# A change to a kernel

A Trainium2 kernel in Tile. Each change is traced through the code before it is run; then its result is given, and at the end why.

## The inputs

From the reference program:

~~~python
kernel_name = 'mk_gnn_resnorm_d1_gnn_r8_4d5555'
~~~

The reference program's inputs, by name, type and shape:

~~~text
x: float32 [12500, 128]
src: int32 [200000]
dst: int32 [200000]
edge_type_9: int32 [200000]
L0_gnn_W_msg: float32 [128, 128]
L0_gnn_b_msg: float32 [128]
L0_gnn_edge_embed: float32 [9, 128]
L0_gnn_W_ih: float32 [384, 128]
L0_gnn_W_hh: float32 [384, 128]
L0_gnn_b_ih: float32 [384]
L0_gnn_b_hh: float32 [384]
~~~

## The kernel

This version passes the check below. Lines that stand in the diff are not repeated here, as marked.

~~~python
import math
from contextlib import ExitStack
import numpy as np
import concourse.bass as bass
import concourse.tile as tile
from concourse import mybir
from concourse._compat import with_exitstack
F32 = mybir.dt.float32
F32R = mybir.dt.float32r
BF = mybir.dt.bfloat16
F16 = mybir.dt.float16
I32 = mybir.dt.int32
AF = mybir.ActivationFunctionType
OP = mybir.AluOpType
AX = mybir.AxisListType
PSUM = bass.MemoryType.PSUM
DRAM = bass.MemoryType.DRAM
N, E, H, NT = 12500, 200000, 128, 9
P = 128
NB = (N + P - 1) // P
CH = 256
NCHUNK = (N + CH - 1) // CH
ROWS = (E + P - 1) // P
FAR = 30000
# ... lines 25 to 83 stand in the diff
    c97 = [consts.tile([97, CH], F32R, name=f"c97_{i}") for i in range(2)]
# ... lines 85 to 90 stand in the diff
        wih = pool.tile([P, 3 * H], F32, name="wih")
        for a, b in ((0, 2), (1, 0), (2, 1)):
            S.dma_start(out=wih[:, a * H:(a + 1) * H], in_=W_ihT[:, b * H:(b + 1) * H])
        S.dma_start(out=whh, in_=W_hhT)
        bm = pool.tile([P, 1], F32, name="bm")
        S.dma_start(out=bm, in_=b_msgT)
        em = pool.tile([P, NT], F32, name="em")
        S.dma_start(out=em, in_=embT)
        bi = pool.tile([1, 2, 512], F32, name="bi")
        V.memset(bi, 0.0)
# ... lines 101 to 112 stand in the diff
        V.tensor_copy(r97, zero)
        V.tensor_copy(r97[:NT, :3 * H], pc[:NT, :3 * H])
        V.tensor_tensor(r97[32:32 + NT, :3 * H], pc[:NT, :3 * H], r97[:NT, :3 * H].bitcast(F32), op=OP.subtract)
        bs = pool.tile([1, 512], F32, name="bs")
        V.tensor_tensor(bs, bi[:, 0], bi[:, 1], op=OP.add)
        V.tensor_copy(r97[64:65], bs)
        V.tensor_tensor(r97[96:97], bs, r97[64:65].bitcast(F32), op=OP.subtract)
        V.memset(zero[64:65, :CH], 1.0)
# ... lines 121 to 154 stand in the diff
        nodes = min(CH, N - n0)
        nb = len(blocks)
# ... lines 157 to 299 stand in the diff
        with tc.tile_pool(name="gs", bufs=1) as gs, tc.tile_pool(name="gw", bufs=2) as gw, \
# ... lines 301 to 306 stand in the diff
            V.memset(ca[96:97], 1.0)
            with tc.For_i(0, ROWS) as i:
                ed = gw.tile([P, 3], I32, name="ed", tag="ed")
                S.dma_start(out=ed, in_=rec[bass.ds(i, 1)].rearrange("a e k -> (a e) k"))
                ef = gw.tile([P, 2], F32, name="ef", tag="ef")
                V.tensor_copy(ef[:, 0:1], ed[:, 0:1])
                V.tensor_scalar(ef[:, 1:2], ed[:, 2:3], 0.0, float(NT - 1), op0=OP.max, op1=OP.min)
                rows = gw.tile([P, H], F32, name="grow", tag="grow")
                G.indirect_dma_start(out=rows, out_offset=None, in_=x,
                                     in_offset=bass.IndirectOffsetOnAxis(ap=ed[:, 1:2], axis=0))
                eq = gw.tile([P, NT], F32, name="geq", tag="geq")
                V.tensor_scalar(eq, iota32[:, :NT], ef[:, 1:2], None, op0=OP.is_equal)
# ... lines 319 to 325 stand in the diff
                    p2 = gp.tile([P, 512], F32, name="p2", tag="p2")
                    T.matmul(p2[:NT, :w], eq, oh[:, :w], start=True, stop=True)
                    V.tensor_tensor(ca[:NT, k:k + w], ca[:NT, k:k + w], p2[:NT, :w], op=OP.add)
            V.tensor_copy(ca[32:32 + NT], ca[:NT])
# ... lines 330 to 336 stand in the diff
    nc = build(arrays)
    r = _run(nc, [arrays], core_ids=[0])
    return r.results[0]["out_0_dram"]
def lay_out(v):
    c = np.ascontiguousarray
    rec = np.zeros((EROWS * P, 3), np.int32)
    rec[:, 0] = FAR
    rec[:E, 0] = v["dst"]
    rec[:E, 1] = v["src"]
    rec[:E, 2] = v["edge_type_9"]
    dst = c(rec[:ROWS * P, 0])
    g = "L0_gnn_"
    return {f"in_{k}_dram": a for k, a in {
        "x": c(v["x"]),
        "xT": c(v["x"].T),
        "rec": rec.reshape(EROWS, P, 3),
        "dst_rows": dst.reshape(ROWS, P),
        "dst_first": c(dst[::P]),
        "slots": slot_table(),
        "W_msg": c(v[g + "W_msg"]),
        "b_msgT": c(v[g + "b_msg"].reshape(H, 1)),
        "embT": c(v[g + "edge_embed"].T),
        "W_ihT": c(v[g + "W_ih"].T),
        "W_hhT": c(v[g + "W_hh"].T),
        "b_ih": c(v[g + "b_ih"].reshape(1, 3 * H)),
        "b_hh": c(v[g + "b_hh"].reshape(1, 3 * H)),
    }.items()}
def build(arrays):
    import concourse.bacc as _bacc
    nc = _bacc.Bacc("TRN2", target_bir_lowering=False, num_devices=1)
    args = [nc.dram_tensor(k, a.shape, mybir.dt.from_np(a.dtype), kind="ExternalInput").ap() for k, a in arrays.items()]
    args.append(nc.dram_tensor("out_0_dram", (N, H), F32, kind="ExternalOutput").ap())
    with tile.TileContext(nc) as tc:
        body(tc, *args)
    return nc
~~~

## The check

Each version is built for the chip and then run in the instruction-level simulator with its race detector on. The run must end, and the outputs must be finite and agree with the reference within bounds. A version can fail by a data race, a semaphore race, a deadlock, NaN or inf, wrong values, a read of memory that it has not written, or a refusal by the build. The simulator fills memory that was never written with NaN and refuses most reads of bytes that still belong to an earlier tile. Tile gives a tile its slot at its first write; tiles of one tag take their slots in the order in which the code first writes them, while other ready work may be reordered; a deadlock over slots is found when the kernel is built.

## Change 1, to the kernel above

~~~diff
--- before.py
+++ after.py
@@ -25,59 +25,102 @@
 EPS = 1e-5
 Z = 5.0
 SEG = 20000
+DENSE = 3072
+COLS = 5
+DIRECT = 48
 def _mu(a, b):
     return E * (math.sqrt(b / N) - math.sqrt(a / N))
 def _up(m):
-    return m + Z * math.sqrt(m) + 4
+    return m + Z * math.sqrt(m) + Z * Z / 6
 def _dn(m):
-    return m - Z * math.sqrt(m) - 4
+    return m - Z * math.sqrt(m) - Z * Z / 6
+def _tiles(m):
+    return math.ceil(_up(m) / P)
 def plan_gather(n0):
+    last = n0 // CH * CH
+    while _tiles(_mu(last, N)) > P or _mu(last, N) > SEG:
+        last += CH
+    t = _tiles(_mu(last, N))
+    back = []
+    for i in range(t):
+        hi = N - 1
+        while hi > last and _up(_mu(hi, N)) <= P * i:
+            hi -= 1
+        lo = last
+        while lo < hi and _dn(_mu(lo + 1, N)) >= P * (i + 1):
+            lo += 1
+        back.append((None, E - P * (i + 1), lo, hi - lo + 1))
+    back.reverse()
     slots, s = [], n0
-    while s < N:
+    parts = math.ceil(_mu(n0, last) / SEG) or 1
+    size = _mu(n0, last) / parts
+    while s < last:
         e = s + 1
-        while e < N and _mu(s, e + 1) <= SEG:
+        while e < last and _mu(s, e + 1) <= size * 1.02:
             e += 1
-        tiles = math.ceil(_up(_mu(s, e)) / P)
-        for i in range(tiles):
+        for i in range(_tiles(_mu(s, e))):
             lo = s
             while lo < e - 1 and _up(_mu(s, lo + 1)) <= P * i:
                 lo += 1
             hi = e - 1
             while hi > lo and _dn(_mu(s, hi)) >= P * (i + 1):
                 hi -= 1
-            slots.append((s, i, lo, hi - lo + 1))
+            slots.append((s, P * i, lo, hi - lo + 1))
         s = e
-    return slots
-SLOTS = plan_gather(0)
-NG = (len(SLOTS) + P - 1) // P
-WMAX = max(w for _, _, _, w in SLOTS)
-EROWS = ROWS + max(i for _, i, _, _ in SLOTS) + 2
+    return back, slots
+def plan_dense(n0, n1):
+    best = {n0: (0.0, None)}
+    for n in range(n0, n1):
+        for w in range(1, min(COLS, n1 - n) + 1):
+            t = _tiles(_mu(n, n + w))
+            if w > 1 and t > 2:
+                break
+            cost = best[n][0] + t * (330 + w * 66)
+            if n + w not in best or cost < best[n + w][0]:
+                best[n + w] = cost, (n, w, t)
+    windows, n = [], n1
+    while n > n0:
+        windows.append(best[n][1])
+        n = windows[-1][0]
+    return windows[::-1]
+def batches(windows):
+    out = []
+    for w in windows:
+        if not out or sum(x[1] for x in out[-1]) + w[1] > COLS:
+            out.append([])
+        out[-1].append(w)
+    return out
+BACK, FORW = plan_gather(DENSE)
+WIN = [plan_dense(b * P, (b + 1) * P) for b in range(DENSE // P)]
+DSLOT = [(n, P * i, n, w) for b in WIN for n, w, t in b for i in range(t)]
+assert max(t for b in WIN for _, _, t in b) * P <= 2048
+NGF = (len(FORW) + P - 1) // P
+NGD = (len(DSLOT) + P - 1) // P
+WMAX = max(s[3] for s in BACK + FORW)
+EROWS = ROWS + max(s[1] for s in FORW + DSLOT) // P + 2
 def slot_table():
-    t = np.zeros((P, 3, NG), np.float32)
-    for k, (s, i, lo, w) in enumerate(SLOTS):
-        t[k % P, :, k // P] = s, P * i, lo
+    t = np.zeros((P, 3, 1 + NGF + NGD), np.float32)
+    for g0, slots in ((0, BACK), (1, FORW), (1 + NGF, DSLOT)):
+        for k, (s, off, lo, w) in enumerate(slots):
+            t[k % P, :, g0 + k // P] = s or 0, off, lo
     return t
 @with_exitstack
 def body(ctx, tc, x, xT, rec, dst_rows, dst_first, slots, W_msg, b_msgT, embT, W_ihT, W_hhT, b_ih, b_hh, out):
     nc = tc.nc
     V, A, T, G, S = nc.vector, nc.scalar, nc.tensor, nc.gpsimd, nc.sync
+    rec_flat = rec.rearrange("r e k -> (r e k)")
     consts = ctx.enter_context(tc.tile_pool(name="consts", bufs=1))
     dram = ctx.enter_context(tc.tile_pool(name="dram", bufs=1, space=DRAM))
     table = dram.tile([N, 3 * H], BF, name="table")
-    iota_i = consts.tile([P, 512], I32, name="iota_i")
-    G.iota(iota_i, pattern=[[1, 512]], base=0, channel_multiplier=0)
-    part_i = consts.tile([P, P], I32, name="part_i")
-    G.iota(part_i, pattern=[[1, P]], base=0, channel_multiplier=-1)
-    iota16 = consts.tile([P, 512], F16, name="iota16")
-    V.tensor_copy(iota16, iota_i)
-    iota32 = consts.tile([P, 512], F32, name="iota32")
-    V.tensor_copy(iota32, iota_i)
+    iota16 = consts.tile([P, NB * COLS], F16, name="iota16")
+    G.iota(iota16, pattern=[[1, NB * COLS]], base=0, channel_multiplier=0, allow_small_or_imprecise_dtypes=True)
+    iota32 = consts.tile([P, P], F32, name="iota32")
+    G.iota(iota32, pattern=[[1, P]], base=0, channel_multiplier=0, allow_small_or_imprecise_dtypes=True)
     ident = consts.tile([P, P], F32, name="ident")
-    V.tensor_scalar(ident, part_i, 0.0, None, op0=OP.is_equal)
-    mhalf = consts.tile([P, 2], F32, name="mhalf")
-    V.memset(mhalf, -0.5)
-    zrow = consts.tile([1, 512], BF, name="zrow")
-    V.memset(zrow, 0.0)
+    G.iota(ident, pattern=[[1, P]], base=0, channel_multiplier=-1, allow_small_or_imprecise_dtypes=True)
+    V.tensor_scalar(ident, ident, 0.0, None, op0=OP.is_equal)
+    zeros = consts.tile([P, 512], BF, name="zeros")
+    V.memset(zeros, 0.0)
     wfold = consts.tile([P, 3 * H], F32, name="wfold")
     whh = consts.tile([P, 3 * H], F32, name="whh")
     r97 = consts.tile([97, 512], F32R, name="r97")
@@ -85,6 +128,7 @@
     csum = consts.tile([NT, NCHUNK], F32, name="csum")
     ones9 = consts.tile([NT, 1], F32, name="ones9")
     V.memset(ones9, 1.0)
+    flag = consts.tile([1, 1], I32, name="flag")
     def weights(pool, ps):
         wm = pool.tile([P, H], F32, name="wm")
         S.dma_start(out=wm, in_=W_msg)
@@ -101,12 +145,12 @@
         for a, b in ((0, 2), (1, 0), (2, 1)):
             S.dma_start(out=bi[:, 0, a * H:(a + 1) * H], in_=b_ih[:, b * H:(b + 1) * H])
         S.dma_start(out=bi[:, 1, H:], in_=b_hh)
-        pf = ps.tile([P, 512], F32, name="acc", tag="acc")
+        pf = ps.tile([P, 512], F32, name="g", tag="g")
         T.matmul(pf[:, :3 * H], wm, wih, start=True, stop=True)
         V.tensor_copy(wfold, pf[:, :3 * H])
         emb = pool.tile([P, NT], F32, name="emb")
         V.tensor_scalar(emb, em, bm, None, op0=OP.add)
-        pc = ps.tile([P, 512], F32, name="acc", tag="acc")
+        pc = ps.tile([P, 512], F32, name="g", tag="g")
         T.matmul(pc[:NT, :3 * H], emb, wih, start=True, stop=True)
         zero = pool.tile([97, 512], F32, name="zero")
         V.memset(zero, 0.0)
@@ -121,34 +165,24 @@
         V.memset(zero[96:97, :CH], 1.0)
         for c in c97:
             V.tensor_copy(c, zero[:, :CH])
-    def build_table(pool, tmp):
-        step = 14
-        for c in range(0, NB, step):
-            nb = min(step, NB - c)
-            full = min(nb, N // P - c)
-            rest = N - (c + full) * P if full < nb else 0
-            xc = tmp.tile([P, step, H], F32, name="xc", tag="xc")
-            xp = pool.tile([P, step, 3, H], BF, name="xp", tag="xp")
-            rr = tmp.tile([P, step, H], F32, name="rr", tag="rr")
-            def move(n, p, f, b0):
-                rows = slice((c + b0) * P, (c + b0) * P + n * p)
-                f(xc[:p, b0:b0 + n], x[rows].rearrange("(b p) f -> p b f", p=p))
-            def store(n, p, b0):
-                rows = slice((c + b0) * P, (c + b0) * P + n * p)
-                S.dma_start(out=table[rows].rearrange("(b p) f -> p b f", p=p),
-                            in_=xp[:p, b0:b0 + n].rearrange("p b k f -> p b (k f)"))
-            move(full, P, lambda o, i: S.dma_start(out=o, in_=i), 0)
-            if rest:
-                move(1, rest, lambda o, i: S.dma_start(out=o, in_=i), full)
-            for p, b0, b1 in ((P, 0, full), (rest, full, nb)):
-                if p and b1 > b0:
-                    A.activation(xp[:p, b0:b1, 0], xc[:p, b0:b1], AF.Copy)
-                    V.tensor_tensor(rr[:p, b0:b1], xc[:p, b0:b1], xp[:p, b0:b1, 0], op=OP.subtract)
-                    A.activation(xp[:p, b0:b1, 1], rr[:p, b0:b1], AF.Copy)
-                    V.tensor_tensor(xp[:p, b0:b1, 2], rr[:p, b0:b1], xp[:p, b0:b1, 1], op=OP.subtract)
-            store(full, P, 0)
-            if rest:
-                store(1, rest, full)
+    def split(xp, tmp):
+        step = 7
+        full = N // P
+        V.memset(xp[:, full:], 0.0)
+        for c in list(range(0, full, step)) + [full]:
+            nb = min(step, full - c) or 1
+            p = P if c < full else N - full * P
+            rows = slice(c * P, c * P + nb * p)
+            xc = tmp.tile([P, step, H], F32, name="xc", tag="xc")[:p, :nb]
+            rr = tmp.tile([P, step, H], F32, name="rr", tag="rr")[:p, :nb]
+            part = [xp[:p, c:c + nb, k * H:(k + 1) * H] for k in range(3)]
+            S.dma_start(out=xc, in_=x[rows].rearrange("(b p) f -> p b f", p=p))
+            A.activation(part[0], xc, AF.Copy)
+            V.tensor_tensor(rr, xc, part[0], op=OP.subtract)
+            A.activation(part[1], rr, AF.Copy)
+            V.tensor_tensor(part[2], rr, part[1], op=OP.subtract)
+            S.dma_start(out=table[rows].rearrange("(b p) f -> p b f", p=p), in_=xp[:p, c:c + nb])
+            yield
     def gru(st, cc, cr, k, work, ps, tag):
         n0 = k * CH
         blocks = [(b, min(P, N - n0 - b * P)) for b in range(CH // P) if n0 + b * P < N]
@@ -157,143 +191,335 @@
         xt = work.tile([P, CH], F32, name="xt", tag="xt")
         S.dma_start(out=xt[:, :nodes], in_=xT[:, n0:n0 + nodes])
         xn = work.tile([P, nb, H], F32, name="xn", tag="xn")
-        if nodes % P:
-            V.memset(xn[:, nb - 1], 0.0)
-        for b, p in blocks:
-            S.dma_start(out=xn[:p, b], in_=x[n0 + b * P:n0 + b * P + p])
         rz = work.tile([P, nb, 2 * H], F32, name="rz", tag="rz")
         t = work.tile([P, nb, H], F32, name="t", tag="t")
         if nodes % P:
-            V.memset(rz[:, nb - 1], 0.0)
-            V.memset(t[:, nb - 1], 0.0)
+            for y in (xn, rz, t):
+                V.memset(y[:, nb - 1], 0.0)
+        for b, p in blocks:
+            S.dma_start(out=xn[:p, b], in_=x[n0 + b * P:n0 + b * P + p])
         for b, p in blocks:
             g = ps.tile([P, 512], F32, name="g", tag=tag)
             c = slice(b * P, b * P + p)
             T.matmul(g[:p], cc[:, c], cr, start=True, stop=False)
             T.matmul(g[:p, H:], xt[:, c], whh, start=False, stop=False)
+            yield 870
             T.matmul(g[:p, :3 * H], st[:, c], wfold, start=False, stop=True)
             A.activation(rz[:p, b], g[:p, H:3 * H], AF.Sigmoid)
             V.tensor_tensor(t[:p, b], rz[:p, b, :H], g[:p, 3 * H:], op=OP.mult)
             V.tensor_tensor(t[:p, b], t[:p, b], g[:p, :H], op=OP.add)
-        n = work.tile([P, nb, H], F32, name="n", tag="n")
-        A.activation(n, t, AF.Tanh)
+            yield 650
+        A.activation(t, t, AF.Tanh)
         d = work.tile([P, nb, H], F32, name="d", tag="d")
-        V.tensor_tensor(d, xn, n, op=OP.subtract)
+        V.tensor_tensor(d, xn, t, op=OP.subtract)
         V.tensor_tensor(d, d, rz[:, :, H:], op=OP.mult)
-        V.tensor_tensor(n, n, xn, op=OP.add)
-        V.tensor_tensor(d, d, n, op=OP.add)
+        V.tensor_tensor(t, t, xn, op=OP.add)
+        V.tensor_tensor(d, d, t, op=OP.add)
         st6 = work.tile([P, nb, 6], F32, name="st6", tag="st6")
         mv = work.tile([P, nb, 2], F32, name="mv", tag="mv")
         for b, p in blocks:
             V.bn_stats(st6[:, b], d[:, b])
             V.bn_aggr(mv[:, b], st6[:, b])
-        rs = work.tile([P, nb, 1], F32, name="rs", tag="rs")
-        V.tensor_scalar(rs, mv[:, :, 1:2], EPS, None, op0=OP.add)
-        G.tensor_tensor(rs, rs, mhalf[:, :nb, None], op=OP.pow)
-        y = work.tile([P, nb, H], F32, name="y", tag="y")
+        v = work.tile([P, 3, nb], F32, name="v", tag="v")
+        V.tensor_scalar(v[:, 0], mv[:, :, 1], EPS, None, op0=OP.add)
+        V.tensor_scalar(v[:, 1].bitcast(I32), v[:, 0].bitcast(I32), -0.5, float(0x5F3759DF), op0=OP.mult, op1=OP.add)
+        for _ in range(4):
+            V.tensor_tensor(v[:, 2], v[:, 1], v[:, 1], op=OP.mult)
+            V.scalar_tensor_tensor(v[:, 2], v[:, 2], -0.5, v[:, 0], op0=OP.mult, op1=OP.mult)
+            V.scalar_tensor_tensor(v[:, 1], v[:, 2], 1.5, v[:, 1], op0=OP.add, op1=OP.mult)
         for b, p in blocks:
-            V.tensor_scalar(y[:p, b], d[:p, b], mv[:p, b, 0:1], rs[:p, b], op0=OP.subtract, op1=OP.mult)
-            S.dma_start(out=out[n0 + b * P:n0 + b * P + p], in_=y[:p, b])
+            V.tensor_scalar(d[:p, b], d[:p, b], mv[:p, b, 0:1], v[:p, 1, b:b + 1], op0=OP.subtract, op1=OP.mult)
+            S.dma_start(out=out[n0 + b * P:n0 + b * P + p], in_=d[:p, b])
+        yield 0
     with ExitStack() as fast:
         def pool(name, bufs, **kw):
             return fast.enter_context(tc.tile_pool(name=name, bufs=bufs, **kw))
-        acc = pool("acc", 3, space=PSUM)
-        gps = pool("gps", 2, space=PSUM)
-        tps = pool("tps", 2, space=PSUM)
-        prep = pool("prep", 1)
-        tmp = pool("tmp", 2)
-        gath = pool("gath", 16)
+        hps = pool("hps", 2, space=PSUM)
+        pps = pool("pps", 2, space=PSUM)
+        acc = pool("acc", 2, space=PSUM)
+        gps = pool("gps", 1, space=PSUM)
+        tps = pool("tps", 1, space=PSUM)
+        keep = pool("keep", 1)
+        prep = pool("prep", 2)
+        tmp = pool("tmp", 1)
+        gath = pool("gath", 12)
         oneh = pool("oneh", 4)
         work = pool("work", 2)
-        first = prep.tile([P, ROWS], I32, name="first")
-        S.dma_start(out=first, in_=bass.AP(tensor=dst_first.tensor, offset=dst_first.offset, ap=[[0, P], [1, ROWS]]))
-        tab = prep.tile([P, 3, NG], F32, name="tab")
-        S.dma_start(out=tab, in_=slots)
-        srcs, rels, typs = [], [], []
-        def prepare(g):
-            below = tmp.tile([P, ROWS], BF, name="below", tag="below")
-            cnt = tmp.tile([P, 4], F32, name="cnt", tag="cnt")
+        xp = keep.tile([P, NB, 3 * H], BF, name="xp")
+        tab = keep.tile([P, 3, 1 + NGF + NGD], F32, name="tab")
+        first = keep.tile([P, ROWS], I32, name="first")
+        def fetch(g):
+            raw = tmp.tile([P, 3 * P], I32, name="raw", tag="raw", bufs=2)
+            if g == 0:
+                n = len(BACK)
+                S.dma_start(out=raw[:n], in_=rec_flat[3 * (E - n * P):3 * E].rearrange("(s e) -> s e", s=n))
+                return raw, n
+            below = tmp.tile([P, ROWS], mybir.dt.uint8, name="below", tag="below")
+            cnt = tmp.tile([P, 4], F32, name="cnt", tag="cnt", bufs=2)
             bnd = tab[:, 0, g:g + 1]
             V.tensor_scalar(below, first, bnd, 0.0, op0=OP.is_lt, op1=OP.add, accum_out=cnt[:, 0:1])
             V.tensor_scalar(cnt[:, 1:2], cnt[:, 0:1], -1.0, 0.0, op0=OP.add, op1=OP.max)
-            ridx = tmp.tile([P, 2], I32, name="ridx", tag="ridx")
+            ridx = tmp.tile([P, 2], I32, name="ridx", tag="ridx", bufs=2)
             V.tensor_copy(ridx[:, 0:1], cnt[:, 1:2])
-            row = tmp.tile([P, P], I32, name="row", tag="row")
+            row = tmp.tile([P, P], I32, name="row", tag="row", bufs=2)
             G.indirect_dma_start(out=row, out_offset=None, in_=dst_rows,
                                  in_offset=bass.IndirectOffsetOnAxis(ap=ridx[:, 0:1], axis=0))
             V.tensor_scalar(below[:, :P], row, bnd, 0.0, op0=OP.is_lt, op1=OP.add, accum_out=cnt[:, 2:3])
             V.scalar_tensor_tensor(cnt[:, 3:4], cnt[:, 1:2], float(P), cnt[:, 2:3], op0=OP.mult, op1=OP.add)
             V.tensor_tensor(ridx[:, 1:2], cnt[:, 3:4], tab[:, 1, g:g + 1], op=OP.add)
-            raw = tmp.tile([P, 3 * P], I32, name="raw", tag="raw")
             G.indirect_dma_start(out=raw, out_offset=None, in_=rec,
                                  in_offset=bass.IndirectOffsetOnAxis(ap=ridx[:, 1:2], axis=1))
+            return raw, P
+        def types(ty, n, tag):
+            eq = prep.tile([P, NT * P + P], BF, name="eq", tag=tag)
+            V.memset(eq[:, NT * n:], 0.0)
+            V.tensor_tensor(eq[:, :NT * n].rearrange("p (s t) -> p s t", t=NT),
+                            ty[:, :n, None].to_broadcast([P, n, NT]),
+                            iota32[:, None, :NT].to_broadcast([P, n, NT]), op=OP.is_equal)
+            return eq
+        def prepare_gather(g):
+            raw, n = fetch(g)
             r3 = raw.rearrange("p (e k) -> p k e", k=3)
-            pl = tmp.tile([P, 3, P], F32, name="pl", tag="pl")
-            V.tensor_scalar(pl[:, 0], r3[:, 0], tab[:, 2, g:g + 1], None, op0=OP.subtract)
-            A.activation(pl[:, 1], r3[:, 1], AF.Copy)
-            V.tensor_scalar(pl[:, 2], r3[:, 2], 0.0, float(NT - 1), op0=OP.max, op1=OP.min)
-            pt = tps.tile([P, 512], F32, name="pt", tag="pt")
-            for q in range(3):
-                T.transpose(pt[:, q * P:(q + 1) * P], pl[:, q], ident)
-            rel = prep.tile([P, P], F32, name=f"rel{g}")
-            A.activation(rel, pt[:, :P], AF.Copy)
-            src = prep.tile([P, P], I32, name=f"src{g}")
-            V.tensor_copy(src, pt[:, P:2 * P])
+            pl = tmp.tile([P, 4, P], F32, name="pl", tag="pl", bufs=2)
+            A.activation(pl[:n, 1], r3[:n, 1], AF.Copy)
+            V.tensor_scalar(pl[:n, 0], r3[:n, 0], tab[:n, 2, g:g + 1], None, op0=OP.subtract)
+            V.tensor_scalar(pl[:n, 2], r3[:n, 2], 0.0, float(NT - 1), op0=OP.max, op1=OP.min)
+            pt = tps.tile([P, 4, P], F32, name="pt", tag="pt")
+            for q in (1, 0, 2):
+                T.transpose(pt[:, q, :n], pl[:n, q], ident[:n, :n])
+            src = prep.tile([P, P], I32, name="src", tag="src")
+            V.tensor_copy(src[:, :n], pt[:, 1, :n])
+            rel = prep.tile([P, P], F32, name="rel", tag="rel")
+            A.activation(rel[:, :n], pt[:, 0, :n], AF.Copy)
             ty = tmp.tile([P, P], F32, name="ty", tag="ty")
-            A.activation(ty, pt[:, 2 * P:3 * P], AF.Copy)
-            eq = prep.tile([P, P, NT + 1], BF, name=f"eq{g}")
-            V.tensor_tensor(eq[:, :, :NT], ty[:, :, None].to_broadcast([P, P, NT]),
-                            iota32[:, None, :NT].to_broadcast([P, P, NT]), op=OP.is_equal)
-            srcs.append(src)
-            rels.append(rel)
-            typs.append(eq)
-        with tc.tile_pool(name="tab", bufs=2) as tp:
-            weights(tp, acc)
-            prepare(0)
-            build_table(tp, tp)
-            for g in range(1, NG):
-                prepare(g)
+            A.activation(ty[:, :n], pt[:, 2, :n], AF.Copy)
+            return src, rel, types(ty, n, "eqg")
+        def prepare_dense(q):
+            g = 1 + NGF + q
+            n = min(P, len(DSLOT) - q * P)
+            raw, _ = fetch(g)
+            r3 = raw.rearrange("p (e k) -> p k e", k=3)
+            pl = tmp.tile([P, 4, P], F32, name="pl", tag="pl", bufs=2)
+            bits = tmp.tile([P, 2, P], I32, name="bits", tag="bits")
+            V.tensor_scalar(bits[:, 0], r3[:, 1], P - 1, None, op0=OP.bitwise_and)
+            V.tensor_scalar(bits[:, 1], r3[:, 1], 7, None, op0=OP.arith_shift_right)
+            A.activation(pl[:, 0], bits[:, 0], AF.Copy)
+            V.tensor_scalar(pl[:, 2], r3[:, 0], tab[:, 2, g:g + 1], None, op0=OP.subtract)
+            V.scalar_tensor_tensor(pl[:, 1], pl[:, 2], float(NB), bits[:, 1], op0=OP.mult, op1=OP.add)
+            V.tensor_scalar(pl[:, 3], r3[:, 2], 0.0, float(NT - 1), op0=OP.max, op1=OP.min)
+            pt = tps.tile([P, 4, P], F32, name="pt", tag="pt")
+            for k in range(4):
+                T.transpose(pt[:, k], pl[:, k], ident)
+            ed = prep.tile([P, 4, P], F32, name="ed", tag="ed")
+            A.activation(ed, pt, AF.Copy)
+            eqw = prep.tile([P, P, COLS], BF, name="eqw", tag="eqw")
+            V.tensor_tensor(eqw, ed[:, 2, :, None].to_broadcast([P, P, COLS]),
+                            iota32[:, None, :COLS].to_broadcast([P, P, COLS]), op=OP.is_equal)
+            return ed, eqw, types(ed[:, 3], n, "eqd")
+        S.dma_start(out=tab, in_=slots)
+        S.dma_start(out=first, in_=bass.AP(tensor=dst_first.tensor, offset=dst_first.offset, ap=[[0, P], [1, ROWS]]))
         chunks, uses = {}, [0] * NCHUNK
-        for _, _, lo, w in SLOTS:
+        for _, _, lo, w in BACK + FORW:
             for k in range(lo // CH, (lo + w - 1) // CH + 1):
                 uses[k] += 1
+        queue = []
+        def drain(n):
+            while len(queue) > n:
+                for _ in queue.pop(0):
+                    pass
+        def counts(k, ps, at):
+            c = c97[k % 2]
+            V.tensor_scalar(c[:NT, at], ps, 0.0, 0.0, op0=OP.add, op1=OP.add, accum_out=csum[:, k:k + 1])
+            A.activation(c[32:32 + NT, at], ps, AF.Copy)
         def finish(k):
             ac = chunks.pop(k)
+            drain(1)
             st = work.tile([P, CH], F32, name="st", tag="st")
             A.activation(st, ac[:, :CH], AF.Copy)
-            c = c97[k % 2]
-            V.tensor_scalar(c[:NT], ac[:NT, CH:], 0.0, 0.0, op0=OP.add, op1=OP.add, accum_out=csum[:, k:k + 1])
-            A.activation(c[32:32 + NT], ac[:NT, CH:], AF.Copy)
-            gru(st, c, r97, k, work, gps, "g")
-        for s, (_, _, lo, w) in enumerate(SLOTS):
-            g, j = divmod(s, P)
+            counts(k, ac[:NT, CH:], slice(0, CH))
+            queue.append(gru(st, c97[k % 2], r97, k, work, gps, "g"))
+        def gather(slot, ready, j, direct):
+            _, _, lo, w = slot
+            src, rel, eq = ready
             rows = gath.tile([P, 3 * H], BF, name="rows", tag="rows")
-            G.indirect_dma_start(out=rows, out_offset=None, in_=table,
-                                 in_offset=bass.IndirectOffsetOnAxis(ap=srcs[g][:, j:j + 1], axis=0))
+            idx = bass.IndirectOffsetOnAxis(ap=src[:, j:j + 1], axis=0)
             oh = oneh.tile([P, WMAX], BF, name="oh", tag="oh")
-            V.tensor_scalar(oh[:, :w], iota16[:, :w], rels[g][:, j:j + 1], None, op0=OP.is_equal)
+            if direct:
+                raw = rows[:, :2 * H].bitcast(F32)
+                G.indirect_dma_start(out=raw, out_offset=None, in_=x, in_offset=idx)
+                ohf = oneh.tile([P, WMAX], F32, name="ohf", tag="ohf", bufs=2)
+                V.tensor_scalar(ohf[:, :w], iota16[:, :w], rel[:, j:j + 1], None, op0=OP.is_equal)
+            else:
+                G.indirect_dma_start(out=rows, out_offset=None, in_=table, in_offset=idx)
+            V.tensor_scalar(oh[:, :w], iota16[:, :w], rel[:, j:j + 1], None, op0=OP.is_equal)
             for k in range(lo // CH, (lo + w - 1) // CH + 1):
                 if k not in chunks:
-                    ac = acc.tile([P, 512], F32, name="acc", tag="acc")
-                    chunks[k] = ac
-                    T.matmul(ac, zrow[:, :P], zrow, start=True, stop=False, skip_group_check=True)
+                    chunks[k] = acc.tile([P, 512], F32, name="acc", tag="acc")
+                    T.matmul(chunks[k], zeros[:, :P], zeros, start=True, stop=False, skip_group_check=True)
                 ac = chunks[k]
                 a, b = max(lo, k * CH), min(lo + w, (k + 1) * CH)
-                mv = oh[:, a - lo:b - lo]
                 uses[k] -= 1
-                for q in range(3):
-                    T.matmul(ac[:, a - k * CH:b - k * CH], rows[:, q * H:(q + 1) * H], mv,
+                if direct:
+                    T.matmul(ac[:, a - k * CH:b - k * CH], raw, ohf[:, a - lo:b - lo],
                              start=False, stop=False, skip_group_check=True)
-                T.matmul(ac[:NT, CH + a - k * CH:CH + b - k * CH], typs[g][:, j, :NT], mv,
+                else:
+                    for q in range(3):
+                        T.matmul(ac[:, a - k * CH:b - k * CH], rows[:, q * H:(q + 1) * H], oh[:, a - lo:b - lo],
+                                 start=False, stop=False, skip_group_check=True)
+                T.matmul(ac[:, CH + a - k * CH:CH + b - k * CH], eq[:, NT * j:NT * j + P], oh[:, a - lo:b - lo],
                          start=False, stop=uses[k] == 0, skip_group_check=True)
                 if uses[k] == 0:
                     finish(k)
-        ct = work.tile([NT, 1], F32, name="ct", tag="ct")
-        V.tensor_reduce(ct, csum, AX.X, OP.add)
-        pt = tps.tile([P, 512], F32, name="pt", tag="pt")
-        T.matmul(pt[:1, :1], ct, ones9, start=True, stop=True)
-        flag = consts.tile([1, 1], I32, name="flag")
-        V.tensor_scalar(flag, pt[:1, :1], float(E), None, op0=OP.not_equal)
+            return w * 5 // 3 + 10
+        dready = {}
+        def dense_slot(s):
+            q, j = divmod(s, P)
+            if j == P // 2 or s == 0:
+                for z in (q, q + 1):
+                    if z < NGD and z not in dready:
+                        dready[z] = prepare_dense(z)
+            return dready[q], j
+        def histogram(b, am, pr, s):
+            for batch in batches(WIN[b]):
+                h = hps.tile([P, COLS * NB], F32, name="h", tag="h")
+                col = batch[0][0] - b * P
+                at = 0
+                for n, w, t in batch:
+                    for i in range(t):
+                        (ed, eqw, eq), j = dense_slot(s)
+                        s += 1
+                        o1 = oneh.tile([P, P], BF, name="o1", tag="o1")
+                        V.tensor_scalar(o1, iota16[:, :P], ed[:, 0, j:j + 1], None, op0=OP.is_equal)
+                        o2 = oneh.tile([P, COLS * NB], BF, name="o2", tag="o2")
+                        V.tensor_scalar(o2[:, :w * NB], iota16[:, :w * NB], ed[:, 1, j:j + 1], None, op0=OP.is_equal)
+                        T.matmul(h[:, at * NB:(at + w) * NB], o1, o2[:, :w * NB], start=i == 0, stop=i == t - 1,
+                                 skip_group_check=True)
+                        T.matmul(pr[:, 3 * H + n - b * P:3 * H + n - b * P + w], eq[:, NT * j:NT * j + P],
+                                 eqw[:, j, :w], start=i == 0, stop=i == t - 1, skip_group_check=True)
+                        yield w * 41 + 30
+                    at += w
+                A.activation(am[:, :, col:col + at].rearrange("p b n -> p n b"),
+                             h[:, :at * NB].rearrange("p (n b) -> p n b", b=NB), AF.Copy)
+        def product(b, am, pr, st):
+            for k in range(NB):
+                T.matmul(pr[:, :3 * H], am[:, k], xp[:, k], start=k == 0, stop=k == NB - 1, skip_group_check=True)
+                yield 163
+            s3 = work.tile([P, 3 * H], F32, name="s3", tag="s3", bufs=1)
+            A.activation(s3, pr[:, :3 * H], AF.Copy)
+            at = slice(b % 2 * P, b % 2 * P + P)
+            counts_at(b, pr[:NT, 3 * H:], at)
+            V.tensor_tensor(s3[:, H:2 * H], s3[:, H:2 * H], s3[:, 2 * H:], op=OP.add)
+            V.tensor_tensor(s3[:, :H], s3[:, :H], s3[:, H:2 * H], op=OP.add)
+            yield 0
+            pt = tps.tile([P, 4, P], F32, name="pt", tag="pt")
+            T.transpose(pt[:, 0], s3[:, :H], ident)
+            A.activation(st[:, at], pt[:, 0], AF.Copy)
+            yield 220
+        def counts_at(b, ps, at):
+            k = b // 2
+            c = cden[k % 2]
+            V.tensor_scalar(c[:NT, at], ps, 0.0, 0.0, op0=OP.add, op1=OP.add, accum_out=dsum[:, b:b + 1])
+            A.activation(c[32:32 + NT, at], ps, AF.Copy)
+        def dense(amp):
+            def sized(gen, n):
+                return gen, n
+            slot = 0
+            prev = None
+            for b in range(len(WIN) + 1):
+                steps = []
+                if b < len(WIN):
+                    am = amp.tile([P, NB, P], F16, name="am", tag="am")
+                    pr = pps.tile([P, 512], F32, name="pr", tag="pr")
+                    n = sum(t for _, _, t in WIN[b])
+                    steps.append((histogram(b, am, pr, slot), n))
+                    slot += n
+                if prev is not None:
+                    pb, pam, ppr = prev
+                    if pb % 2 == 0:
+                        st = work.tile([P, CH], F32, name="dst", tag="dst")
+                    steps.append((product(pb, pam, ppr, st), NB + 2))
+                done = [0] * len(steps)
+                live = set(range(len(steps)))
+                while live:
+                    i = min(live, key=lambda i: done[i] / steps[i][1])
+                    c = next(steps[i][0], None)
+                    done[i] += 1
+                    if c is None:
+                        live.discard(i)
+                    else:
+                        yield c
+                if prev is not None and pb % 2:
+                    drain(1)
+                    queue.append(gru(st, cden[pb // 2 % 2], r97, pb // 2, work, gps, "g"))
+                prev = (b, am, pr) if b < len(WIN) else None
+        cden = [keep.tile([97, CH], F32R, name=f"cden{i}") for i in range(2)]
+        dsum = keep.tile([NT, len(WIN)], F32, name="dsum")
+        V.memset(csum, 0.0)
+        slots_all = [(s, 0, j) for j, s in enumerate(BACK)] + \
+                    [(s, 1 + j // P, j % P) for j, s in enumerate(FORW)]
+        ready = {0: prepare_gather(0)}
+        seen = 0
+        def one():
+            nonlocal seen
+            slot, g, j = slots_all[seen]
+            if g not in ready:
+                ready[g] = prepare_gather(g)
+            if j == P // 3 and g + 1 <= NGF and g + 1 not in ready:
+                ready[g + 1] = prepare_gather(g + 1)
+            seen += 1
+            return gather(slot, ready[g], j, seen <= DIRECT)
+        with tc.tile_pool(name="tab", bufs=2) as tp:
+            builder = split(xp, tp)
+            with tc.tile_pool(name="wts", bufs=1) as wp:
+                weights(wp, gps)
+            for c in cden:
+                V.tensor_copy(c, c97[0].bitcast(F32))
+            while seen < DIRECT:
+                next(builder, None)
+                for _ in range(3):
+                    one()
+                if queue:
+                    for _ in queue.pop(0):
+                        pass
+            for _ in builder:
+                pass
+        amp = pool("amp", 2)
+        stream = dense(amp)
+        total = sum(t * (w * 41 + 30) for b in WIN for _, w, t in b) + len(WIN) * NB * 163 + NCHUNK * 3100
+        left = len(slots_all) - seen
+        budget = 0.0
+        share = total / left
+        live = True
+        while seen < len(slots_all):
+            one()
+            budget += share
+            while budget > 0 and (queue or live):
+                if queue:
+                    c = next(queue[0], None)
+                    if c is None:
+                        queue.pop(0)
+                        continue
+                    budget -= c
+                    if not live:
+                        continue
+                c = next(stream, None)
+                if c is None:
+                    live = False
+                else:
+                    budget -= c
+        for c in stream:
+            if queue and next(queue[0], None) is None:
+                queue.pop(0)
+        while queue:
+            for _ in queue.pop(0):
+                pass
+        ct = keep.tile([NT, 2], F32, name="ct")
+        V.tensor_reduce(ct[:, 0:1], csum, AX.X, OP.add)
+        V.tensor_reduce(ct[:, 1:2], dsum, AX.X, OP.add)
+        V.tensor_tensor(ct[:, 0:1], ct[:, 0:1], ct[:, 1:2], op=OP.add)
+        pt = tps.tile([P, 4, P], F32, name="pt", tag="pt")
+        T.matmul(pt[:1, 0, :1], ct[:, 0:1], ones9, start=True, stop=True)
+        V.tensor_scalar(flag, pt[:1, 0, :1], float(E), None, op0=OP.not_equal)
     tc.strict_bb_all_engine_barrier()
     bad = nc.values_load(flag, min_val=0, max_val=1)
     with tc.If(bad != 0):
@@ -301,6 +527,8 @@
                 tc.tile_pool(name="gp", bufs=2, space=PSUM) as gp:
             sa = gs.tile([P, NCHUNK * CH], F32, name="sa")
             V.memset(sa, 0.0)
+            wide = gs.tile([P, 512], F32, name="wide")
+            G.iota(wide, pattern=[[1, 512]], base=0, channel_multiplier=0, allow_small_or_imprecise_dtypes=True)
             ca = gs.tile([97, NCHUNK * CH], F32, name="ca")
             V.memset(ca, 0.0)
             V.memset(ca[64:65], 1.0)
@@ -319,7 +547,7 @@
                 for k in range(0, NCHUNK * CH, 512):
                     w = min(512, NCHUNK * CH - k)
                     oh = gw.tile([P, 512], F32, name="goh", tag="goh")
-                    V.tensor_scalar(oh[:, :w], iota32[:, :w], float(k), ef[:, 0:1], op0=OP.add, op1=OP.is_equal)
+                    V.tensor_scalar(oh[:, :w], wide[:, :w], float(k), ef[:, 0:1], op0=OP.add, op1=OP.is_equal)
                     p1 = gp.tile([P, 512], F32, name="p1", tag="p1")
                     T.matmul(p1[:, :w], rows, oh[:, :w], start=True, stop=True)
                     V.tensor_tensor(sa[:, k:k + w], sa[:, k:k + w], p1[:, :w], op=OP.add)
@@ -330,7 +558,8 @@
             with tc.tile_pool(name="gg", bufs=1) as gg:
                 for k in range(NCHUNK):
                     cols = slice(k * CH, (k + 1) * CH)
-                    gru(sa[:, cols], ca[:, cols], r97.bitcast(F32), k, gg, gp, "g2")
+                    for _ in gru(sa[:, cols], ca[:, cols], r97.bitcast(F32), k, gg, gp, "g2"):
+                        pass
 def kernel(**inputs):
     from concourse.bass_utils import run_bass_kernel_spmd as _run
     arrays = lay_out({k: np.asarray(v) for k, v in inputs.items()})
~~~

### Trace

**Step 1. Hunks in order.**
- Plan: new `DENSE`, `COLS`, `DIRECT`; margins become `Z*Z/6`; slots split into `BACK`, `FORW` and `DSLOT`, with matching `slot_table` columns.
- - Constants: `iota16` [P,490] F16, `iota32` [P,128], `ident` in place, `zeros`; `flag` is declared earlier.
- `weights`: PSUM tag `g` of `gps`.
- `split`: fills resident `xp` and DRAM `table`, as a generator.
- `gru`: generator, in-place tanh, Newton rsqrt in `v`.
- Fast part: pools `hps`, `pps`, `acc`, `gps`, `tps`, `keep`, `amp`; new `fetch`, `prepare_*`, `histogram`, `product`, `dense`, queue and final count.
- Fallback: `wide` replaces the long `iota32`; `gru` is iterated.

**Step 2. Plans.** For `last`=10752, mu is about 14511, up about 15118, hence 119 tiles; 10496 gives about 16732 edges, over 128 tiles. `BACK` has 119 slots, and `back.reverse()` makes slot s start at E-128(119-s), matching `rec_flat[3*(E-n*P):3*E]` row s. `FORW` covers nodes 3072 to 10751, about 86340 edges, in 5 or 6 segments of at most about 17.6k. Its width is about (10·132+128)/8.5, near 175 nodes, so `WMAX` is under 200. Node 0: mu 1789, up 2005, 16 tiles, 2048, so the assert holds. The dense limit 3072 is 12 chunks and 24 blocks, disjoint from chunk 12 onward.

**Step 3. PSUM.** 2+2+2+1+1 = 8 banks. `h` is 490·4 = 1960 bytes, one bank. `acc` fell from 3 to 2: can three chunks be open? A slot reaching chunk k+2 has `lo` within 200 nodes of its start, hence in k+1 or later, and `lo` is monotone within and across segments. Chunk k therefore reached `uses[k] == 0`, and its `finish` is already written. Two suffice.

**Step 4. SBUF, in bytes per partition.**
- consts: 992+512+512+1024+1536+1536+2048+2048+224+32+32 = 10496.
- - keep: 75264 + 256 + 6272 + 2048 + 96 + 32 = 83968.
- prep: 2·(512+512+2560+2048+1280+2560) = 18944.
- tmp: 3072+1568+64+64+1024+4096+512+1024 = 11424.
- gath: 9216.
- - oneh with `WMAX` 200: 1664+1600+1024+3968 = 8256.
- work: 2·8320+1536 = 18176.
- amp: 2·25088 = 50176.

The sum is 210656, against about 208 KiB. It fits with about 2.1 KB left. The Trainium skill's SBUF page gives this limit as approximate, so the narrow margin remains a risk. While `tab` and `wts` are open, they need about 25 KB and `amp` does not yet exist.

**Step 5. `split`.** c = 0, 7, ..., 91, then 97: 15 trips. The trip at 91 has nb 6, and the trip at 97 has nb 1, p 84. Is unread memory exposed in the last block of `xp`? `V.memset(xp[:, full:], 0.0)` precedes and fills partitions 84 to 127. The direct loop makes 16 passes of 3 slots, and `for _ in builder` finishes before any gather from `table`. The first 48 slots read `x` into a bitcast 512-byte view, and their matmul has F32 on both sides.

**Step 6. Preparation.** For g=0 only `raw[:n]` is written and only `[:n]` is read. Transposes use `ident[:n, :n]`, giving columns :119; the `eq` tail is memset from NT·119. The stationary slice for j=127 ends at 1271, inside 1280. Output rows past the first 9 come from the neighbouring slots' columns of `eq`, and only `[:NT]` is read. Group g+1 is prepared at j=42, when g-1 has no later reader, so two buffers suffice. Dense groups 0 and 1 are prepared at s=0, and group 2 at j=64 of group 1, after the last use of group 0.

**Step 7. New vector operands.** The `bitwise_and` and `arith_shift_right` have I32 input and output. Of the pair (src&127, src>>7), the second gives at most 97. `below` is uint8 holding 0 or 1, while `accum_out` is F32, so a count of 1563 is not narrowed. Whether a builder check objects to a uint8 main output is not shown. F16 holds iota values to 489 exactly. In `product`, F16 `am` meets BF `xp`; neither side is fp32, and the Trainium skill states no ban on such a pair. This too stays a small open risk.

**Step 8. Histogram accumulation.** Does `start=i == 0` per window destroy others' sums? The Trainium skill's PSUM page says the first flag clears bits over the whole bank but leaves the data. In `h`, window groups run one after another; a finished window's columns are never written again. The same holds for `pr[:, 3H+...]`. `product(b)` starts on columns :384 of `pr` b only in the next round, when `histogram` writes the other `pr`; its `start=k==0` leaves the count columns intact. Mapping: `rel*98 + hi`; rel=-1 gives at most -1, rel≥w gives at least w·98, so neither matches. `am[:, k]` has source-low by destination, and `xp[:, k]` the rows of block k. The products agree.

**Step 9. Interleaved generators.** Can `cden` be overwritten before its gru reads it? After pair m-1 the queue may be [gru m-2, gru m-1], and `counts_at` for block 2m writes the same `cden[m%2]`. Before that come at least 98 product steps, and each budget turn advances `queue[0]` before `stream`; the tail loop also advances it once per stream step. A gru has 5 yields, so both finish. For `c97`, `drain(1)` in `finish` leaves at most gru k-1, which uses the other buffer. Only `queue[0]` is ever partly emitted, so one `gps` bank cannot be wanted twice; its other user, `weights`, has ended. `pt` in `tps` is taken and read without a yield between. `s3` and `st` are released in order. No slot cycle appears.

**Step 10. gru arithmetic.** The seed computes -0.5·bits + 0x5F3759DF in fp32; rounding by up to about 64 integer steps is negligible for a seed. Each trip gives y(1.5-0.5vy²), and four trips converge. In chunk 48 the second block has 84 rows; `xn`, `rz` and `t` are memset beforehand, so `d`, `mv` and `v` are finite everywhere.

**Step 11. Count and fallback.** `V.memset(csum, 0.0)` covers columns 0 to 11, which nobody else writes; `dsum` gets all 24. The sum should be 200000, exact in fp32. Margins are near five sigma, and an undercount raises `flag`. In the fallback `wide` is written before use, `iota32[:, :NT]` still fits, and three tags by two buffers take six banks.

**Step 12. Weighing.** No fault was followed to a failure. The riskiest new access is the reuse of the `pr` bank by windows and then `product`, closed by `prev = (b, am, pr)`, which defers the product until every window's group is complete. Residual risks are the SBUF margin of about 2.1 KB and builder acceptance of the uint8 output and the F16 by BF matmul. The forecast is that the version passes.

Verdict before the run: it passes the check (chance of passing: 79 in 100).

### Result

The version passed the check.

## Why change 1 passed

A near version deadlocked:

~~~text
DeadlockException: Deadlock detected!
Tile acc_573 (needed by I-574, InstMatmult from kernel.py::358) is waiting for a slot of tag 'acc' (without tag= or offset=, a tile's tag is its name) of pool 'acc' (bufs=2); all of that tag's slots are held by acc_203, acc_321.
Tile eq_6497 (needed by I-6498, InstMemset from kernel.py::275) is waiting for a slot of tag 'eqg' of pool 'prep' (bufs=2); all of that tag's slots are held by eq_137, eq_862.
Tile xt_2837 (needed by I-2838, InstDMACopy from kernel.py::192) is waiting for a slot of tag 'xt' (without tag= or offset=, a tile's tag is its name) of pool 'work' (bufs=2); all of that tag's slots are held by xt_1410, xt_733.
[cut]
~~~

From that version to this one:

~~~diff
--- before.py
+++ after.py
@@ -38,7 +38,7 @@
     return math.ceil(_up(m) / P)
 def plan_gather(n0):
-    last = n0
+    last = n0 // CH * CH
     while _tiles(_mu(last, N)) > P or _mu(last, N) > SEG:
-        last += 1
+        last += CH
     t = _tiles(_mu(last, N))
     back = []
~~~

The fragile place is `acc`, two PSUM slots for open chunks, because `slots_all` runs `BACK` first and then `FORW`. An accumulator is freed only after `uses[k] == 0`, and `uses` counts slots of both lists.

In the near version `last += 1` stops at about node 10609 by recount, inside chunk 41 (10496 to 10751). `BACK` opens that chunk, but its remaining uses come from `FORW` slots at the end of the stream, so one slot stays held. Chunk 42 takes the other. A slot of `BACK` that straddles chunks 42 and 43 then needs a third before 42 has finished.

The message fits: `acc_573` waits while `acc_203` and `acc_321` hold both slots. The number 573 lies between `eq_137` and `eq_862`, the holders of `eqg`. So the block likely falls while `BACK` is still being gathered. The waits for `eqg` and `xt` likely follow from it.

`last = n0 // CH * CH` and `last += CH` give 10752 = 42·256. `BACK` then touches only chunks 42 to 48 and `FORW` only 12 to 41. Every `BACK` chunk closes before `FORW` starts, and inside each list at most two chunks are open. The deciding rule, that a tile waits while all slots of its tag are held, comes from the message; the chunk order comes from the code.

On a chip. No chip run of this version is shown, and a pass in the simulator leaves that open.

The trace in hindsight. The forecast was right, but the reason given for `acc` was incomplete. Step 3 decided it with "`lo` is monotone within and across segments". That holds inside `BACK` and across the segments of `FORW`, but is false for the whole stream: from `BACK` to `FORW` it falls from chunk 48 to node 3072. Only the alignment of `last` makes that harmless, and the step never names it.

Step 9 is false in "leaves at most gru k-1, which uses the other buffer": after chunk 48 comes chunk 12, and both use `c97[0]`. The budget turns during the dozens of slots before chunk 12 closes are what finish gru 48.

The pass settles the SBUF margin, the uint8 output of `below`, and the F16 by BF matmul for build and simulator only.

To carry over. When a stream of accumulating slots is reordered so that a later range runs first, check that no accumulator chunk is shared by the two ranges. A shared chunk holds its PSUM slot until the other range reaches it.
